# A change to a kernel

A Trainium2 kernel in Tile for eight cores. Each change is traced through the code before it is run; then its result is given, and at the end why.

## The inputs

From the reference program:

~~~python
kernel_name = 'mk_macaron_d1_jaxref_r8_b718cc'
~~~

The reference program's inputs, by name, type and shape, before any split over the cores:

~~~text
L0_attn_x: bfloat16 [8, 256, 128]
L0_attn_W_q: bfloat16 [128, 128]
L0_attn_W_k: bfloat16 [128, 128]
L0_attn_W_v: bfloat16 [128, 128]
L0_attn_W_o: bfloat16 [128, 128]
L0_ffn_gate_w: bfloat16 [8, 128]
L0_ffn_shared_gate: bfloat16 [256, 128]
L0_ffn_shared_up: bfloat16 [256, 128]
L0_ffn_shared_down: bfloat16 [128, 256]
L0_ffn_r_gate: bfloat16 [8, 256, 128]
L0_ffn_r_up: bfloat16 [8, 256, 128]
L0_ffn_r_down: bfloat16 [8, 128, 256]
~~~

## The kernel

This version passes the check below.

~~~python
import math
import numpy as np
from concourse import mybir
A = mybir.AluOpType
F = mybir.ActivationFunctionType
X = mybir.AxisListType.X
BF = mybir.dt.bfloat16
F16 = mybir.dt.float16
F32 = mybir.dt.float32
U32 = mybir.dt.uint32
H = 128
NE = 8
EPS = 1e-5
SAFE = (70.0 * 8.0**0.5) ** 2
GROUPS = [list(range(8))]
ET = mybir.EngineType
def input_shard_spec():
    return {"L0_attn_x": (("core_a", "core_b", "hbm"), None, None)}
def _tables():
    import ml_dtypes
    d = np.arange(H) % 8
    freq = np.exp(-math.log(10000.0) * (2.0 * (d // 2)) / 8.0)
    col = np.arange(256)
    pos = 2 * (col % 128) + col // 128
    ang = freq[:, None] * pos[None, :]
    c = np.cos(ang)
    s = np.sin(ang) * np.where(d % 2 == 0, -1.0, 1.0)[:, None]
    sc = 8.0**-0.25
    cs = np.stack([c * sc, c * sc, s * sc, s * sc], axis=1).reshape(H, 4 * 256)
    i = np.arange(H)
    ident = np.eye(H)
    swap = np.eye(H)[i ^ 1]
    block = (i[:, None] // 8 == i[None, :] // 8).astype(np.float64)
    idt = np.concatenate([ident, swap, block], axis=1)
    bf = (idt.astype(ml_dtypes.bfloat16), cs.astype(ml_dtypes.bfloat16))
    jm = np.zeros((H, 4))
    for j in range(4):
        jm[:, j] = (np.arange(H) % 32) // 8 == j
    f32 = np.concatenate([np.arange(H)[:, None], np.zeros((H, 1)), jm, np.zeros((H, 2))], axis=1)
    f32[:, 6:8] = -0.5
    return bf, f32.astype(np.float32)
class Ctx:
    pass
def kernel(tc, ins, outs):
    nc = tc.nc
    V, S, P, T = nc.vector, nc.scalar, nc.gpsimd, nc.tensor
    out = outs[0]
    bf_np, f32_np = _tables()
    id_d = nc.inline_tensor(bf_np[0], name="mk_const_id")
    cb_d = nc.inline_tensor(bf_np[1], name="mk_const_cs")
    cf_d = nc.inline_tensor(f32_np, name="mk_const_f32")
    with tc.sbuf_pool(name="w", bufs=1) as wp:
        k = Ctx()
        def wt(name, shape, dt=BF):
            return wp.tile(shape, dt, name=name)
        k.x = wt("x", [128, 2, H])
        idt = wt("idt", [128, 384])
        cb = wt("cb", [128, 1024])
        cf = wt("cf", [128, 8], F32)
        gw = wt("gw", [8, H])
        sgn = wt("sgn", [128, 2, 128])
        sun = wt("sun", [128, 2, 128])
        sdn = wt("sdn", [128, 256])
        wn = wt("wn", [128, 4, 128])
        sgT = wt("sgT", [128, 1, 256])
        suT = wt("suT", [128, 1, 256])
        sdT = wt("sdT", [128, 2, 128])
        rgT = wt("rgT", [128, 1, 2048])
        ruT = wt("ruT", [128, 1, 2048])
        rdT = wt("rdT", [128, 2, 1024])
        wT = wt("wT", [128, 4, 128])
        xin = ins["L0_attn_x"][:, :, :].rearrange("b t h -> (b t) h")
        nc.sync.dma_start(out=k.x[:], in_=xin.rearrange("(p j) h -> p j h", j=2))
        def tr(t, ap):
            nc.sync.dma_start_transpose(out=t[:], in_=ap)
        tr(ruT, ins["L0_ffn_r_up"][:, :, :].rearrange("e f h -> (e f) h"))
        tr(rgT, ins["L0_ffn_r_gate"][:, :, :].rearrange("e f h -> (e f) h"))
        tr(rdT, ins["L0_ffn_r_down"][:, :, :].rearrange("e h f -> (e h) f"))
        nc.scalar.dma_start(out=idt[:], in_=id_d[:, :])
        nc.scalar.dma_start(out=gw[:], in_=ins["L0_ffn_gate_w"][:, :])
        P.dma_start(out=cf[:], in_=cf_d[:, :])
        nc.scalar.dma_start(out=sgn[:], in_=ins["L0_ffn_shared_gate"][:, :].rearrange("(f p) h -> p f h", p=128))
        nc.scalar.dma_start(out=sun[:], in_=ins["L0_ffn_shared_up"][:, :].rearrange("(f p) h -> p f h", p=128))
        nc.scalar.dma_start(out=sdn[:], in_=ins["L0_ffn_shared_down"][:, :])
        for i, w in enumerate("qkvo"):
            nc.sync.dma_start(out=wn[:, i], in_=ins["L0_attn_W_" + w][:, :])
        nc.sync.dma_start(out=cb[:], in_=cb_d[:, :])
        ident = idt[:, 0:128]
        swap = idt[:, 128:256]
        block = idt[:, 256:384]
        ctab = cb[:, 0:512].rearrange("p (a t) -> p a t", a=2)
        stab = cb[:, 512:1024].rearrange("p (a t) -> p a t", a=2)
        iotap = cf[:, 0:1]
        jmask = cf[:, 2:6]
        mhalf = cf[:, 6:8]
        wqT, wkT, wvT, woT = (wT[:, i] for i in range(4))
        junk = wt("junk", [128, 512])
        V.memset(junk[:], 0.0)
        ones = wt("ones", [128, 128])
        V.memset(ones[:], 1.0)
        vaug = wt("vaug", [128, 2, 16, 9])
        V.memset(vaug[:], 1.0)
        iota = wt("iota", [128, 1024], F16)
        P.iota(iota[:], pattern=[[1, 1024]], base=0, channel_multiplier=0, allow_small_or_imprecise_dtypes=True)
        gwT = wt("gwT", [128, 8])
        nsg = wt("nsg", [128, 8], F32)
        gwc = wt("gwc", [8, 128], F32)
        gws = wt("gws", [8, 1], F32)
        gwn = wt("gwn", [8, 2, 128])
        gwT2 = wt("gwT2", [128, 2, 8])
        wog = wt("wog", [128, 2, 8])
        wsw = wt("wsw", [128, 2, 128])
        m8b = wt("m8b", [128, 2, 8], F32)
        ixb_ = wt("ixb_", [128, 2, 8], U32)
        def warm(dst, n):
            for _ in range(n):
                T.matmul(dst, lhsT=ident, rhs=junk[:], start=True, stop=True, skip_group_check=True)
        def stats(sp, xt, n):
            st = sp.tile([128, 2, 6], F32, name=f"st{n}")
            mv = sp.tile([128, 2, 2], F32, name=f"mv{n}")
            rs = sp.tile([128, 2], F32, name=f"rs{n}")
            nmr = sp.tile([128, 2], F32, name=f"nmr{n}")
            ve = sp.tile([128, 2], F32, name=f"ve{n}")
            for j in range(2):
                V.bn_stats(st[:, j], xt[:, j])
            for j in range(2):
                V.bn_aggr(mv[:, j], st[:, j])
            V.tensor_scalar(ve[:], mv[:, :, 1], EPS, None, A.add)
            P.tensor_tensor(rs[:], ve[:], mhalf, A.pow)
            return mv, rs, nmr
        def normed(sp, xt, mv, rs, nmr, n):
            y = sp.tile([128, 2, H], BF, name=f"y{n}")
            V.scalar_tensor_tensor(nmr[:], mv[:, :, 0], -1.0, rs[:], A.mult, A.mult)
            for j in range(2):
                S.activation(y[:, j], xt[:, j], F.Identity, bias=nmr[:, j : j + 1], scale=rs[:, j : j + 1])
            return y
        def pick(lg, m8, ix):
            for j in range(2):
                V.max(m8[:, j], lg[:, j])
            for j in range(2):
                V.max_index(ix[:, j], m8[:, j], lg[:, j])
        def ffn(xt, n, out_dt):
            first = n == 1
            with tc.sbuf_pool(name=f"f{n}", bufs=1) as sp, tc.psum_pool(name=f"fp{n}", bufs=1, reuse_waits="tile") as pp:
                def ps(name, tag, shape, dt=F32):
                    bufs = {"misc": 1, "xe": 2, "gu": 4, "acc": 1}[tag]
                    return pp.tile(shape, dt, name=f"{name}{n}", tag=tag, bufs=bufs)
                def sb(name, shape, dt=BF):
                    return sp.tile(shape, dt, name=f"{name}{n}")
                acc = ps("acc", "acc", [128, 2, 256])
                accf = acc[:].rearrange("p j t -> p (j t)")
                if first:
                    m8, ix = sb("m8", [128, 2, 8], F32), sb("ix", [128, 2, 8], U32)
                    warm(accf, 5)
                    px = ps("px", "xe", [128, 2, 128], BF)
                    xT = sb("xT", [128, 2, 128])
                    for j in range(2):
                        T.transpose(px[:, j], xt[:, j], ident)
                    S.copy(xT[:], px[:])
                    pg = ps("pg", "misc", [128, 8], BF)
                    T.transpose(pg[:], gw[:], ident[0:8, 0:8])
                else:
                    m8, ix = m8b, ixb_
                mv, rs, nmr = stats(sp, xt, n)
                if first:
                    V.tensor_copy(gwT[:], pg[:])
                    lg = ps("lg", "gu", [128, 3, 8])
                    for j in range(2):
                        T.matmul(lg[:, j], lhsT=xT[:, j], rhs=gwT[:], start=True, stop=True)
                    T.matmul(lg[:, 2], lhsT=ones[:], rhs=gwT[:], start=True, stop=True)
                    L = sb("L", [128, 2, 8], F32)
                    V.tensor_scalar(nsg[:], lg[:, 2], -1.0, None, A.mult)
                    for j in range(2):
                        V.scalar_tensor_tensor(L[:, j], nsg[:], mv[:, j, 0:1], lg[:, j], A.mult, A.add)
                    pick(L, m8, ix)
                key = sb("key", [128, 2], F32)
                idf = sb("idf", [128, 2], F32)
                z = sb("z", [128, 2], F32)
                th = sb("th", [128, 2], F32)
                rss = sb("rss", [128, 2], F32)
                D = sb("D", [128, 2, 1024])
                V.tensor_scalar(key[:], ix[:, :, 0], 128.0, iotap, A.mult, A.add)
                def onehot(q, j):
                    c = slice(q * 512, q * 512 + 512)
                    V.tensor_scalar(D[:, j, c], iota[:, c], key[:, j : j + 1], None, A.is_equal)
                onehot(0, 0)
                onehot(0, 1)
                V.tensor_tensor(z[:], m8[:, :, 0], rs[:], A.mult)
                S.activation(th[:], z[:], F.Tanh, scale=0.5)
                y = normed(sp, xt, mv, rs, nmr, n)
                onehot(1, 0)
                onehot(1, 1)
                V.scalar_tensor_tensor(rss[:], th[:], 1.0, rs[:], A.add, A.mult)
                ys = sb("ys", [128, 2, H])
                for j in range(2):
                    V.tensor_scalar(ys[:, j], xt[:, j], mv[:, j, 0:1], rss[:, j : j + 1], A.subtract, A.mult)
                if first:
                    p1 = ps("p1", "gu", [128, 4, 128], BF)
                    for f in range(2):
                        T.transpose(p1[:, f], sgn[:, f], ident)
                        T.transpose(p1[:, 2 + f], sun[:, f], ident)
                    S.copy(sgT[:, 0], p1[:, 0:2].rearrange("p a b -> p (a b)"))
                    S.copy(suT[:, 0], p1[:, 2:4].rearrange("p a b -> p (a b)"))
                warm(accf, 4)
                pT = ps("pT", "misc", [128, 2, 128], BF)
                yT = sb("yT", [128, 2, 128])
                for j in range(2):
                    T.transpose(pT[:, j], y[:, j], ident)
                S.copy(yT[:], pT[:])
                yTf = yT[:].rearrange("p j t -> p (j t)")
                xe = sb("xe", [128, NE, 2, 128])
                def gather(q):
                    for j in range(2):
                        pe = ps("pe", "xe", [128, 4, 128])
                        T.matmul(pe[:], lhsT=ys[:, j], rhs=D[:, j, q * 512 : q * 512 + 512], start=True, stop=True)
                        dst = xe[:, q * 4 : q * 4 + 4, j]
                        if j == 0:
                            S.activation(dst, pe[:], F.Copy, scale=0.5)
                        else:
                            V.tensor_scalar(dst, pe[:], 0.5, None, A.mult)
                gather(0)
                gather(1)
                V.tensor_copy(idf[:], ix[:, :, 0])
                dg = sb("dg", [128, 2, 128])
                for j in range(2):
                    V.tensor_scalar(dg[:, j], ident, idf[:, j : j + 1], None, A.mult)
                gs = ps("gs", "gu", [128, 2, 256])
                us = ps("us", "gu", [128, 2, 256])
                for f in range(2):
                    T.matmul(gs[:, f], lhsT=sgT[:, 0, f * 128 : f * 128 + 128], rhs=yTf, start=True, stop=True)
                for f in range(2):
                    T.matmul(us[:, f], lhsT=suT[:, 0, f * 128 : f * 128 + 128], rhs=yTf, start=True, stop=True)
                ss = sb("ss", [128, 2, 256])
                us_ = sb("us_", [128, 2, 256])
                hs = sb("hs", [128, 2, 256])
                S.activation(ss[:], gs[:], F.Silu)
                S.copy(us_[:], us[:])
                P.tensor_tensor(hs[:], ss[:], us_[:], A.mult)
                def expand(w, f):
                    t = ps("r", "gu", [128, 256])
                    for e in range(NE):
                        c = e * 256 + f * 128
                        T.matmul(
                            t[:], lhsT=w[:, 0, c : c + 128], rhs=xe[:, e].rearrange("p j t -> p (j t)"),
                            start=(e == 0), stop=(e == NE - 1),
                        )
                    return t
                ixs = sb("ixs", [128, 256])
                M = sb("M", [128, NE, 256])
                h = sb("h", [128, 2, 256])
                sg = sb("sg", [128, 2, 256])
                hm = sb("hm", [128, NE, 2, 256])
                def down(w, lh, last=False):
                    for j in range(2):
                        T.matmul(
                            acc[:, j, 0:128], lhsT=lh[:, j * 128 : j * 128 + 128], rhs=w,
                            start=down.first, stop=last, skip_group_check=True,
                        )
                        down.first = False
                down.first = True
                order = [0, 1, 6, 2, 3, 4, 7, 5]
                pool_e = (6, 7)
                for f in range(2):
                    g = expand(rgT, f)
                    S.activation(sg[:, f], g[:], F.Silu)
                    if f == 0:
                        ixb = ps("ixb", "misc", [128, 2, 128])
                        for j in range(2):
                            T.matmul(ixb[:, j], lhsT=ones[:], rhs=dg[:, j], start=True, stop=True)
                        V.tensor_copy(ixs[:], ixb[:].rearrange("p j t -> p (j t)"))
                        for e in range(NE):
                            V.tensor_scalar(M[:, e], ixs[:], float(e), None, A.is_equal)
                    u = expand(ruT, f)
                    if f == 1:
                        if first:
                            prep_late(ps)
                        for fs in range(2):
                            down(sdT[:, fs], hs[:, fs])
                        for e in range(NE):
                            down(rdT[:, 0, e * 128 : e * 128 + 128], hm[:, e, 0])
                    V.tensor_tensor(h[:, f], sg[:, f], u[:], A.mult)
                    for e in order:
                        eng = P if e in pool_e else V
                        eng.tensor_tensor(hm[:, e, f], h[:, f], M[:, e], A.mult)
                for e in order:
                    down(rdT[:, 1, e * 128 : e * 128 + 128], hm[:, e, 1], e == order[-1])
                if first:
                    finish_late()
                xo = wt(f"xo{n}", [128, 2, H], out_dt)
                for j in range(2):
                    V.scalar_tensor_tensor(xo[:, j], acc[:, j, 0:128], 0.5, xt[:, j], A.mult, A.add)
            return xo
        late = {}
        def prep_sd(ps):
            pass
        def prep_late(ps):
            p2 = ps("p2", "xe", [128, 6, 128], BF)
            p3 = ps("p3", "xe", [128, 2, 128])
            for f in range(2):
                T.transpose(p2[:, f], sdn[:, f * 128 : f * 128 + 128], ident)
            for i in range(4):
                T.transpose(p2[:, 2 + i], wn[:, i], ident)
            for i in range(2):
                T.matmul(p3[:, i], lhsT=wn[:, i], rhs=swap, start=True, stop=True)
            S.copy(sdT[:], p2[:, 0:2])
            late.update(p2=p2, p3=p3)
        def finish_late():
            S.copy(wT[:], late["p2"][:, 2:6])
            S.copy(wsw[:], late["p3"][:])
        def gate_late(pp):
            V.tensor_reduce(gws[:], gw[:], X, A.add)
            V.tensor_scalar(gws[:], gws[:], 1.0 / H, None, A.mult)
            V.tensor_scalar(gwc[:], gw[:], gws[:], None, A.subtract)
            V.tensor_copy(gwn[:, 0], gwc[:])
            V.tensor_tensor(gwn[:, 1], gwc[:], gwn[:, 0], A.subtract)
            pg = pp.tile([128, 2, 8], BF, name="pg2", tag="m", bufs=2)
            for i in range(2):
                T.transpose(pg[:, i], gwn[:, i], ident[0:8, 0:8])
            V.tensor_copy(gwT2[:], pg[:])
            pw = pp.tile([128, 8], F32, name="pwog", tag="m", bufs=2)
            for i in range(2):
                T.matmul(pw[:], lhsT=wn[:, 3], rhs=gwT2[:, i], start=(i == 0), stop=(i == 1))
            V.tensor_copy(wog[:, 0], pw[:])
            V.tensor_tensor(wog[:, 1], pw[:], wog[:, 0], A.subtract)
        def attn(xt):
            n = 2
            with tc.sbuf_pool(name="at", bufs=1) as sp, tc.psum_pool(name="ap", bufs=1, reuse_waits="tile") as pp:
                def sb(name, shape, dt=BF):
                    return sp.tile(shape, dt, name=f"a_{name}")
                def ps(name, tag, shape, dt=F32):
                    return pp.tile(shape, dt, name=f"p_{name}", tag=tag, bufs={"s": 3, "m": 2}[tag])
                t1, t2, q, sq = (sb(nm, [128, 2, 256]) for nm in ("t1", "t2", "q", "sq"))
                km = sb("km", [128, 4, 256])
                E = sb("E", [128, 4, 4, 2, 256])
                a = sb("a", [128, 2, H])
                mv, rs, nmr = stats(sp, xt, n)
                y = normed(sp, xt, mv, rs, nmr, n)
                pT = ps("yT", "m", [128, 2, 128], BF)
                yT = sb("yT", [128, 2, 128])
                pab = ps("pab", "s", [128, 2, 2, 256])
                warm(pab[:, 0].rearrange("p a b -> p (a b)"), 3)
                for j in range(2):
                    T.transpose(pT[:, j], y[:, j], ident)
                    V.tensor_copy(yT[:, j], pT[:, j])
                yTf = yT[:].rearrange("p j t -> p (j t)")
                for i, w in enumerate((wqT, wkT)):
                    T.matmul(pab[:, 0, i], lhsT=w, rhs=yTf, start=True, stop=True)
                for i in range(2):
                    T.matmul(pab[:, 1, i], lhsT=wsw[:, i], rhs=yTf, start=True, stop=True)
                pv = ps("pv", "m", [128, 2, 128])
                for j in range(2):
                    T.matmul(pv[:, j], lhsT=yT[:, j], rhs=wvT, start=True, stop=True)
                S.activation(sq[:], pab[:, 0], F.Square)
                n2 = ps("n2", "m", [128, 2, 256])
                T.matmul(n2[:].rearrange("p a t -> p (a t)"), lhsT=block, rhs=sq[:].rearrange("p a t -> p (a t)"), start=True, stop=True)
                S.copy(vaug[:, :, :, 0:8], pv[:].rearrange("p j (h d) -> p j h d", d=8))
                V.tensor_tensor(t1[:], ctab, pab[:, 0], A.mult)
                V.tensor_tensor(t2[:], stab, pab[:, 1], A.mult)
                nm2 = sb("nm2", [128, 2], F32)
                pr = sb("pr", [128, 1], F32)
                bad = sb("bad", [128, 1])
                jms = sb("jms", [128, 4], F32)
                V.tensor_reduce(nm2[:], n2[:], X, A.max)
                V.tensor_tensor(q[:], t1[:], t2[:], A.add)
                V.tensor_tensor(pr[:], nm2[:, 0:1], nm2[:, 1:2], A.mult)
                V.scalar_tensor_tensor(jms[:], pr[:].broadcast_to([128, 4]), SAFE, jmask, A.is_le, A.mult)
                for j in range(4):
                    V.tensor_scalar(km[:, j], q[:, 1], jms[:, j : j + 1], None, A.mult)
                V.tensor_scalar(bad[:], pr[:], SAFE, None, A.is_le)
                o = ps("o", "m", [128, 2, 16, 9])
                begun = [True]
                def scores(j, gp):
                    st = ps("st", "s", [128, 2, 2, 256])
                    for i in range(2):
                        for gg in range(2):
                            r = 32 * (2 * gp + gg)
                            T.matmul(
                                st[:, gg, i], lhsT=km[r : r + 32, j, i * 128 : i * 128 + 128],
                                rhs=q[r : r + 32, 0], start=True, stop=True, tile_position=(r, 0),
                            )
                    S.activation(E[:, j, 2 * gp : 2 * gp + 2], st[:], F.Exp)
                def values(j, gp):
                    for gg in range(2):
                        g = 2 * gp + gg
                        for lt in range(2):
                            for i in range(2):
                                T.matmul(
                                    o[:, lt, 4 * g + j], lhsT=E[:, j, g, i, lt * 128 : lt * 128 + 128],
                                    rhs=vaug[:, i, 4 * g + j], start=begun[0], stop=(i == 1), skip_group_check=True,
                                )
                                begun[0] = False
                units = [(j, gp) for j in range(4) for gp in range(2)]
                for u in range(2):
                    scores(*units[u])
                hi = sb("xhi", [128, 2, 128])
                lo = sb("xlo", [128, 2, 128])
                xT = sb("xT", [128, 4, 128])
                flag = sb("flag", [1, 1], mybir.dt.int32)
                for u in range(8):
                    if u + 2 < 8:
                        scores(*units[u + 2])
                    if u == 0:
                        gate_late(pp)
                    if u == 2:
                        pf = ps("flag", "m", [1, 1])
                        T.matmul(pf[:], lhsT=bad[:], rhs=ones[:, 0:1], start=True, stop=True)
                        V.tensor_scalar(flag[:], pf[:], 128.0, None, A.subtract)
                    if u == 3:
                        V.tensor_copy(hi[:], xt[:])
                        V.tensor_tensor(lo[:], xt[:], hi[:], A.subtract)
                        px = ps("px", "m", [128, 4, 128], BF)
                        for j in range(2):
                            T.transpose(px[:, j], hi[:, j], ident)
                            T.transpose(px[:, 2 + j], lo[:, j], ident)
                        V.tensor_copy(xT[:], px[:])
                    values(*units[u])
                lg = ps("lg", "m", [128, 2, 8])
                lgf = [True]
                def lmm(j, lhsT, rhs, stop=False):
                    T.matmul(lg[:, j], lhsT=lhsT, rhs=rhs, start=lgf[0], stop=stop, skip_group_check=True)
                    lgf[0] = False
                for j in range(2):
                    lmm(j, xT[:, j], gwT2[:, 0])
                    lmm(j, xT[:, j], gwT2[:, 1])
                    lmm(j, xT[:, 2 + j], gwT2[:, 0])
                ri = sb("ri", [128, 2, 16], F32)
                V.reciprocal(ri[:], o[:, :, :, 8])
                V.tensor_tensor(
                    a[:].rearrange("p j (h d) -> p j h d", d=8), o[:, :, :, 0:8],
                    ri[:, :, :, None].broadcast_to([128, 2, 16, 8]), A.mult,
                )
                rv = nc.values_load(flag[:], min_val=-128, max_val=0)
                with tc.If(rv < 0):
                    exact(sb, ps, q, a)
                pT = ps("aT", "s", [128, 2, 128], BF)
                aT = sb("aT", [128, 2, 128])
                for j in range(2):
                    T.transpose(pT[:, j], a[:, j], ident)
                V.tensor_copy(aT[:], pT[:])
                po = ps("wo", "s", [128, 2, 128])
                for j in range(2):
                    T.matmul(po[:, j], lhsT=aT[:, j], rhs=woT, start=True, stop=True)
                for j in range(2):
                    lmm(j, aT[:, j], wog[:, 0])
                    lmm(j, aT[:, j], wog[:, 1], True)
                xo = wt("x2", [128, 2, H], F32)
                for j in range(2):
                    V.tensor_tensor(xo[:, j], xt[:, j], po[:, j], A.add)
                pick(lg, m8b, ixb_)
            return xo
        def exact(sb, ps, q, a):
            km = sb("xkm", [128, 4, 256])
            o = sb("xo", [128, 2, 16, 9], F32)
            nm = sb("xnm", [128, 1], F32)
            pr = sb("xpr", [128, 2, 128])
            prT = sb("xprT", [128, 2, 128])
            ri = sb("xri", [128, 2, 16], F32)
            for j in range(4):
                V.tensor_scalar(km[:, j], q[:, 1], jmask[:, j : j + 1], None, A.mult)
            for lt in range(2):
                for j in range(4):
                    for g in range(4):
                        hd = 4 * g + j
                        st = ps("xst", "s", [128, 256])
                        T.matmul(
                            st[:], lhsT=q[32 * g : 32 * g + 32, 0, lt * 128 : lt * 128 + 128],
                            rhs=km[32 * g : 32 * g + 32, j], start=True, stop=True, tile_position=(32 * g, 0),
                        )
                        V.tensor_reduce(nm[:], st[:], X, A.max, negate=True)
                        S.activation(pr[:], st[:].rearrange("p (i t) -> p i t", i=2), F.Exp, bias=nm[:])
                        pt = ps("xpt", "s", [128, 2, 128], BF)
                        for i in range(2):
                            T.transpose(pt[:, i], pr[:, i], ident)
                        V.tensor_copy(prT[:], pt[:])
                        po = ps("xpo", "s", [128, 9])
                        for i in range(2):
                            T.matmul(po[:], lhsT=prT[:, i], rhs=vaug[:, i, hd], start=(i == 0), stop=(i == 1))
                        V.tensor_copy(o[:, lt, hd], po[:])
            V.reciprocal(ri[:], o[:, :, :, 8])
            V.tensor_tensor(
                a[:].rearrange("p j (h d) -> p j h d", d=8), o[:, :, :, 0:8],
                ri[:, :, :, None].broadcast_to([128, 2, 16, 8]), A.mult,
            )
        with tc.manual_schedule(engines={ET.PE, ET.Activation, ET.DVE, ET.Pool}):
            x1 = ffn(k.x, 1, F32)
            x2 = attn(x1)
            x3 = ffn(x2, 3, BF)
            gate = P.nop()
        tc.hold_ready_signals(GROUPS, gate.ins)
        every = wt("every", [128, 8, 256])
        with tc.collective(replica_groups=GROUPS, shared_outs=[every[:]], sems=1) as cc:
            (recv,) = cc.sems
            cc.remote_dma_broadcast_einops(
                every[:], x3[:].rearrange("p j h -> p (j h)"), remote_sem=recv, repeat="R p f -> S p R f"
            )
            cc.wait_inc(recv, 16, acquire=[every[:]])
        nc.sync.dma_start(out=out[:, :, :].rearrange("r (p j) h -> p r (j h)", j=2), in_=every[:])
~~~

## The check

Each version is built for the chip and then run in the instruction-level simulator with its race detector on. The run must end, and the outputs must be finite and agree with the reference within bounds. A version can fail by a data race, a semaphore race, a deadlock, NaN or inf, wrong values, a read of memory that it has not written, or a refusal by the build. The simulator fills memory that was never written with NaN and refuses most reads of bytes that still belong to an earlier tile. Tile gives a tile its slot at its first write; tiles of one tag take their slots in the order in which the code first writes them, while other ready work may be reordered; a deadlock over slots is found when the kernel is built.

## Change 1, to the kernel above

~~~diff
--- before.py
+++ after.py
@@ -1,5 +1,6 @@
 import math
 import numpy as np
+import concourse.bass as bass
 from concourse import mybir
 A = mybir.AluOpType
 F = mybir.ActivationFunctionType
@@ -32,29 +33,27 @@
     swap = np.eye(H)[i ^ 1]
     block = (i[:, None] // 8 == i[None, :] // 8).astype(np.float64)
     idt = np.concatenate([ident, swap, block], axis=1)
-    bf = (idt.astype(ml_dtypes.bfloat16), cs.astype(ml_dtypes.bfloat16))
     jm = np.zeros((H, 4))
     for j in range(4):
         jm[:, j] = (np.arange(H) % 32) // 8 == j
-    f32 = np.concatenate([np.arange(H)[:, None], np.zeros((H, 1)), jm, np.zeros((H, 2))], axis=1)
-    f32[:, 6:8] = -0.5
-    return bf, f32.astype(np.float32)
+    cols = np.concatenate([np.arange(H)[:, None], np.zeros((H, 1)), jm, np.full((H, 2), -0.5)], axis=1)
+    idt = np.concatenate([idt, cols], axis=1)
+    return idt.astype(ml_dtypes.bfloat16), cs.astype(ml_dtypes.bfloat16)
 class Ctx:
     pass
 def kernel(tc, ins, outs):
     nc = tc.nc
     V, S, P, T = nc.vector, nc.scalar, nc.gpsimd, nc.tensor
     out = outs[0]
-    bf_np, f32_np = _tables()
-    id_d = nc.inline_tensor(bf_np[0], name="mk_const_id")
-    cb_d = nc.inline_tensor(bf_np[1], name="mk_const_cs")
-    cf_d = nc.inline_tensor(f32_np, name="mk_const_f32")
+    id_np, cs_np = _tables()
+    id_d = nc.inline_tensor(id_np, name="mk_const_id")
+    cb_d = nc.inline_tensor(cs_np, name="mk_const_cs")
     with tc.sbuf_pool(name="w", bufs=1) as wp:
         k = Ctx()
         def wt(name, shape, dt=BF):
             return wp.tile(shape, dt, name=name)
         k.x = wt("x", [128, 2, H])
-        idt = wt("idt", [128, 384])
+        idt = wt("idt", [128, 392])
         cb = wt("cb", [128, 1024])
         cf = wt("cf", [128, 8], F32)
         gw = wt("gw", [8, H])
@@ -77,8 +76,7 @@
         tr(rgT, ins["L0_ffn_r_gate"][:, :, :].rearrange("e f h -> (e f) h"))
         tr(rdT, ins["L0_ffn_r_down"][:, :, :].rearrange("e h f -> (e h) f"))
         nc.scalar.dma_start(out=idt[:], in_=id_d[:, :])
-        nc.scalar.dma_start(out=gw[:], in_=ins["L0_ffn_gate_w"][:, :])
-        P.dma_start(out=cf[:], in_=cf_d[:, :])
+        P.dma_start(out=gw[:], in_=ins["L0_ffn_gate_w"][:, :])
         nc.scalar.dma_start(out=sgn[:], in_=ins["L0_ffn_shared_gate"][:, :].rearrange("(f p) h -> p f h", p=128))
         nc.scalar.dma_start(out=sun[:], in_=ins["L0_ffn_shared_up"][:, :].rearrange("(f p) h -> p f h", p=128))
         nc.scalar.dma_start(out=sdn[:], in_=ins["L0_ffn_shared_down"][:, :])
@@ -92,10 +90,14 @@
         stab = cb[:, 512:1024].rearrange("p (a t) -> p a t", a=2)
         iotap = cf[:, 0:1]
         jmask = cf[:, 2:6]
-        mhalf = cf[:, 6:8]
+        mh = wt("mh", [128, 2], F32)
+        V.memset(mh[:], -0.5)
+        mhalf = mh[:]
         wqT, wkT, wvT, woT = (wT[:, i] for i in range(4))
         junk = wt("junk", [128, 512])
         V.memset(junk[:], 0.0)
+        preload = wt("preload", [128, 1], F32)
+        S.activation(preload[:], junk[:, 0:1], F.Silu)
         ones = wt("ones", [128, 128])
         V.memset(ones[:], 1.0)
         vaug = wt("vaug", [128, 2, 16, 9])
@@ -112,10 +114,13 @@
         wsw = wt("wsw", [128, 2, 128])
         m8b = wt("m8b", [128, 2, 8], F32)
         ixb_ = wt("ixb_", [128, 2, 8], U32)
-        def warm(dst, n):
+        def warm(dst, n, rhs=None):
             for _ in range(n):
-                T.matmul(dst, lhsT=ident, rhs=junk[:], start=True, stop=True, skip_group_check=True)
-        def stats(sp, xt, n):
+                T.matmul(
+                    dst, lhsT=junk[:, 0:128], rhs=junk[:] if rhs is None else rhs,
+                    start=True, stop=True, skip_group_check=True,
+                )
+        def stats(sp, xt, n, on_act=False):
             st = sp.tile([128, 2, 6], F32, name=f"st{n}")
             mv = sp.tile([128, 2, 2], F32, name=f"mv{n}")
             rs = sp.tile([128, 2], F32, name=f"rs{n}")
@@ -126,7 +131,11 @@
             for j in range(2):
                 V.bn_aggr(mv[:, j], st[:, j])
             V.tensor_scalar(ve[:], mv[:, :, 1], EPS, None, A.add)
-            P.tensor_tensor(rs[:], ve[:], mhalf, A.pow)
+            if on_act:
+                S.activation(nmr[:], ve[:], F.Ln)
+                S.activation(rs[:], nmr[:], F.Exp, scale=-0.5)
+            else:
+                P.tensor_tensor(rs[:], ve[:], mhalf, A.pow)
             return mv, rs, nmr
         def normed(sp, xt, mv, rs, nmr, n):
             y = sp.tile([128, 2, H], BF, name=f"y{n}")
@@ -159,10 +168,12 @@
                     S.copy(xT[:], px[:])
                     pg = ps("pg", "misc", [128, 8], BF)
                     T.transpose(pg[:], gw[:], ident[0:8, 0:8])
+                    warm(accf, 1)
                 else:
                     m8, ix = m8b, ixb_
                 mv, rs, nmr = stats(sp, xt, n)
                 if first:
+                    V.tensor_copy(cf[:], idt[:, 384:392])
                     V.tensor_copy(gwT[:], pg[:])
                     lg = ps("lg", "gu", [128, 3, 8])
                     for j in range(2):
@@ -179,15 +190,21 @@
                 th = sb("th", [128, 2], F32)
                 rss = sb("rss", [128, 2], F32)
                 D = sb("D", [128, 2, 1024])
-                V.tensor_scalar(key[:], ix[:, :, 0], 128.0, iotap, A.mult, A.add)
                 def onehot(q, j):
                     c = slice(q * 512, q * 512 + 512)
                     V.tensor_scalar(D[:, j, c], iota[:, c], key[:, j : j + 1], None, A.is_equal)
+                def gate_score():
+                    V.tensor_tensor(z[:], m8[:, :, 0], rs[:], A.mult)
+                    S.activation(th[:], z[:], F.Tanh, scale=0.5)
+                    return normed(sp, xt, mv, rs, nmr, n)
+                if first:
+                    y = gate_score()
+                V.tensor_scalar(key[:], ix[:, :, 0], 128.0, iotap, A.mult, A.add)
+                V.tensor_copy(idf[:], ix[:, :, 0])
                 onehot(0, 0)
                 onehot(0, 1)
-                V.tensor_tensor(z[:], m8[:, :, 0], rs[:], A.mult)
-                S.activation(th[:], z[:], F.Tanh, scale=0.5)
-                y = normed(sp, xt, mv, rs, nmr, n)
+                if not first:
+                    y = gate_score()
                 onehot(1, 0)
                 onehot(1, 1)
                 V.scalar_tensor_tensor(rss[:], th[:], 1.0, rs[:], A.add, A.mult)
@@ -195,13 +212,17 @@
                 for j in range(2):
                     V.tensor_scalar(ys[:, j], xt[:, j], mv[:, j, 0:1], rss[:, j : j + 1], A.subtract, A.mult)
                 if first:
-                    p1 = ps("p1", "gu", [128, 4, 128], BF)
+                    warm(accf, 3)
+                    p1 = ps("p1", "gu", [128, 6, 128], BF)
                     for f in range(2):
                         T.transpose(p1[:, f], sgn[:, f], ident)
                         T.transpose(p1[:, 2 + f], sun[:, f], ident)
+                        T.transpose(p1[:, 4 + f], sdn[:, f * 128 : f * 128 + 128], ident)
                     S.copy(sgT[:, 0], p1[:, 0:2].rearrange("p a b -> p (a b)"))
                     S.copy(suT[:, 0], p1[:, 2:4].rearrange("p a b -> p (a b)"))
-                warm(accf, 4)
+                    late["p1"] = p1
+                warm(accf, 3, D[:, 1, 0:512])
+                warm(accf, 2, D[:, 1, 512:1024])
                 pT = ps("pT", "misc", [128, 2, 128], BF)
                 yT = sb("yT", [128, 2, 128])
                 for j in range(2):
@@ -220,7 +241,6 @@
                             V.tensor_scalar(dst, pe[:], 0.5, None, A.mult)
                 gather(0)
                 gather(1)
-                V.tensor_copy(idf[:], ix[:, :, 0])
                 dg = sb("dg", [128, 2, 128])
                 for j in range(2):
                     V.tensor_scalar(dg[:, j], ident, idf[:, j : j + 1], None, A.mult)
@@ -264,6 +284,8 @@
                     g = expand(rgT, f)
                     S.activation(sg[:, f], g[:], F.Silu)
                     if f == 0:
+                        if first:
+                            S.copy(sdT[:], late["p1"][:, 4:6])
                         ixb = ps("ixb", "misc", [128, 2, 128])
                         for j in range(2):
                             T.matmul(ixb[:, j], lhsT=ones[:], rhs=dg[:, j], start=True, stop=True)
@@ -272,12 +294,10 @@
                             V.tensor_scalar(M[:, e], ixs[:], float(e), None, A.is_equal)
                     u = expand(ruT, f)
                     if f == 1:
-                        if first:
-                            prep_late(ps)
+                        for e in order:
+                            down(rdT[:, 0, e * 128 : e * 128 + 128], hm[:, e, 0])
                         for fs in range(2):
                             down(sdT[:, fs], hs[:, fs])
-                        for e in range(NE):
-                            down(rdT[:, 0, e * 128 : e * 128 + 128], hm[:, e, 0])
                     V.tensor_tensor(h[:, f], sg[:, f], u[:], A.mult)
                     for e in order:
                         eng = P if e in pool_e else V
@@ -285,43 +305,31 @@
                 for e in order:
                     down(rdT[:, 1, e * 128 : e * 128 + 128], hm[:, e, 1], e == order[-1])
                 if first:
-                    finish_late()
+                    prep_late(ps)
                 xo = wt(f"xo{n}", [128, 2, H], out_dt)
                 for j in range(2):
                     V.scalar_tensor_tensor(xo[:, j], acc[:, j, 0:128], 0.5, xt[:, j], A.mult, A.add)
             return xo
         late = {}
-        def prep_sd(ps):
-            pass
         def prep_late(ps):
-            p2 = ps("p2", "xe", [128, 6, 128], BF)
-            p3 = ps("p3", "xe", [128, 2, 128])
-            for f in range(2):
-                T.transpose(p2[:, f], sdn[:, f * 128 : f * 128 + 128], ident)
-            for i in range(4):
-                T.transpose(p2[:, 2 + i], wn[:, i], ident)
-            for i in range(2):
-                T.matmul(p3[:, i], lhsT=wn[:, i], rhs=swap, start=True, stop=True)
-            S.copy(sdT[:], p2[:, 0:2])
-            late.update(p2=p2, p3=p3)
-        def finish_late():
-            S.copy(wT[:], late["p2"][:, 2:6])
-            S.copy(wsw[:], late["p3"][:])
-        def gate_late(pp):
             V.tensor_reduce(gws[:], gw[:], X, A.add)
             V.tensor_scalar(gws[:], gws[:], 1.0 / H, None, A.mult)
             V.tensor_scalar(gwc[:], gw[:], gws[:], None, A.subtract)
             V.tensor_copy(gwn[:, 0], gwc[:])
             V.tensor_tensor(gwn[:, 1], gwc[:], gwn[:, 0], A.subtract)
-            pg = pp.tile([128, 2, 8], BF, name="pg2", tag="m", bufs=2)
+            p2 = ps("p2", "xe", [128, 4, 128], BF)
+            p3 = ps("p3", "xe", [128, 2, 128])
+            pg = ps("pg2", "misc", [128, 2, 8], BF)
+            for i in range(4):
+                T.transpose(p2[:, i], wn[:, i], ident)
+            for i in range(2):
+                T.matmul(p3[:, i], lhsT=wn[:, i], rhs=swap, start=True, stop=True)
             for i in range(2):
                 T.transpose(pg[:, i], gwn[:, i], ident[0:8, 0:8])
-            V.tensor_copy(gwT2[:], pg[:])
-            pw = pp.tile([128, 8], F32, name="pwog", tag="m", bufs=2)
-            for i in range(2):
-                T.matmul(pw[:], lhsT=wn[:, 3], rhs=gwT2[:, i], start=(i == 0), stop=(i == 1))
-            V.tensor_copy(wog[:, 0], pw[:])
-            V.tensor_tensor(wog[:, 1], pw[:], wog[:, 0], A.subtract)
+            S.activation(preload[:], ones[:, 0:1], F.Ln)
+            S.copy(wT[:], p2[:])
+            S.copy(wsw[:], p3[:])
+            S.copy(gwT2[:], pg[:])
         def attn(xt):
             n = 2
             with tc.sbuf_pool(name="at", bufs=1) as sp, tc.psum_pool(name="ap", bufs=1, reuse_waits="tile") as pp:
@@ -333,40 +341,47 @@
                 km = sb("km", [128, 4, 256])
                 E = sb("E", [128, 4, 4, 2, 256])
                 a = sb("a", [128, 2, H])
-                mv, rs, nmr = stats(sp, xt, n)
-                y = normed(sp, xt, mv, rs, nmr, n)
+                mv, rs, nmr = stats(sp, xt, n, on_act=True)
+                pab = [ps(f"pab{i}", "s", [128, 2, 256]) for i in range(2)]
+                junkp = pab[0][:].rearrange("p a b -> p (a b)")
+                pw = ps("wog", "m", [128, 8])
                 pT = ps("yT", "m", [128, 2, 128], BF)
                 yT = sb("yT", [128, 2, 128])
-                pab = ps("pab", "s", [128, 2, 2, 256])
-                warm(pab[:, 0].rearrange("p a b -> p (a b)"), 3)
+                y = sb("y", [128, 2, H])
+                warm(junkp, 5)
+                for i in range(2):
+                    T.matmul(pw[:], lhsT=wn[:, 3], rhs=gwT2[:, i], start=(i == 0), stop=(i == 1))
+                V.tensor_copy(wog[:, 0], pw[:])
+                V.tensor_tensor(wog[:, 1], pw[:], wog[:, 0], A.subtract)
+                for j in range(2):
+                    V.tensor_scalar(y[:, j], xt[:, j], mv[:, j, 0:1], rs[:, j : j + 1], A.subtract, A.mult)
+                warm(junkp, 5)
                 for j in range(2):
                     T.transpose(pT[:, j], y[:, j], ident)
-                    V.tensor_copy(yT[:, j], pT[:, j])
+                V.tensor_copy(yT[:], pT[:])
                 yTf = yT[:].rearrange("p j t -> p (j t)")
                 for i, w in enumerate((wqT, wkT)):
-                    T.matmul(pab[:, 0, i], lhsT=w, rhs=yTf, start=True, stop=True)
+                    T.matmul(pab[0][:, i], lhsT=w, rhs=yTf, start=True, stop=True)
                 for i in range(2):
-                    T.matmul(pab[:, 1, i], lhsT=wsw[:, i], rhs=yTf, start=True, stop=True)
+                    T.matmul(pab[1][:, i], lhsT=wsw[:, i], rhs=yTf, start=True, stop=True)
                 pv = ps("pv", "m", [128, 2, 128])
                 for j in range(2):
                     T.matmul(pv[:, j], lhsT=yT[:, j], rhs=wvT, start=True, stop=True)
-                S.activation(sq[:], pab[:, 0], F.Square)
+                S.activation(sq[:], pab[0][:], F.Square)
                 n2 = ps("n2", "m", [128, 2, 256])
                 T.matmul(n2[:].rearrange("p a t -> p (a t)"), lhsT=block, rhs=sq[:].rearrange("p a t -> p (a t)"), start=True, stop=True)
                 S.copy(vaug[:, :, :, 0:8], pv[:].rearrange("p j (h d) -> p j h d", d=8))
-                V.tensor_tensor(t1[:], ctab, pab[:, 0], A.mult)
-                V.tensor_tensor(t2[:], stab, pab[:, 1], A.mult)
+                V.tensor_tensor(t2[:], stab, pab[1][:], A.mult)
+                V.tensor_tensor(t1[:], ctab, pab[0][:], A.mult)
                 nm2 = sb("nm2", [128, 2], F32)
-                pr = sb("pr", [128, 1], F32)
-                bad = sb("bad", [128, 1])
-                jms = sb("jms", [128, 4], F32)
+                safe = sb("safe", [128, 1], F32)
+                safeb = sb("safeb", [128, 1])
                 V.tensor_reduce(nm2[:], n2[:], X, A.max)
                 V.tensor_tensor(q[:], t1[:], t2[:], A.add)
-                V.tensor_tensor(pr[:], nm2[:, 0:1], nm2[:, 1:2], A.mult)
-                V.scalar_tensor_tensor(jms[:], pr[:].broadcast_to([128, 4]), SAFE, jmask, A.is_le, A.mult)
+                V.tensor_scalar(safe[:], nm2[:, 0:1], nm2[:, 1:2], SAFE, A.mult, A.is_le)
                 for j in range(4):
-                    V.tensor_scalar(km[:, j], q[:, 1], jms[:, j : j + 1], None, A.mult)
-                V.tensor_scalar(bad[:], pr[:], SAFE, None, A.is_le)
+                    V.tensor_scalar(km[:, j], q[:, 1], jmask[:, j : j + 1], safe[:], A.mult, A.mult)
+                V.tensor_copy(safeb[:], safe[:])
                 o = ps("o", "m", [128, 2, 16, 9])
                 begun = [True]
                 def scores(j, gp):
@@ -378,7 +393,12 @@
                                 st[:, gg, i], lhsT=km[r : r + 32, j, i * 128 : i * 128 + 128],
                                 rhs=q[r : r + 32, 0], start=True, stop=True, tile_position=(r, 0),
                             )
-                    S.activation(E[:, j, 2 * gp : 2 * gp + 2], st[:], F.Exp)
+                    if (j, gp) == (3, 1):
+                        for gg in range(2):
+                            S.activation(E[:, j, 2 * gp + gg], st[:, gg], F.Exp)
+                        S.activation(preload[:], junk[:, 0:1], F.Silu)
+                    else:
+                        S.activation(E[:, j, 2 * gp : 2 * gp + 2], st[:], F.Exp)
                 def values(j, gp):
                     for gg in range(2):
                         g = 2 * gp + gg
@@ -400,14 +420,13 @@
                     if u + 2 < 8:
                         scores(*units[u + 2])
                     if u == 0:
-                        gate_late(pp)
+                        V.tensor_copy(hi[:], xt[:])
+                        V.tensor_tensor(lo[:], xt[:], hi[:], A.subtract)
                     if u == 2:
                         pf = ps("flag", "m", [1, 1])
-                        T.matmul(pf[:], lhsT=bad[:], rhs=ones[:, 0:1], start=True, stop=True)
+                        T.matmul(pf[:], lhsT=safeb[:], rhs=ones[:, 0:1], start=True, stop=True)
                         V.tensor_scalar(flag[:], pf[:], 128.0, None, A.subtract)
                     if u == 3:
-                        V.tensor_copy(hi[:], xt[:])
-                        V.tensor_tensor(lo[:], xt[:], hi[:], A.subtract)
                         px = ps("px", "m", [128, 4, 128], BF)
                         for j in range(2):
                             T.transpose(px[:, j], hi[:, j], ident)
@@ -443,39 +462,38 @@
                 for j in range(2):
                     lmm(j, aT[:, j], wog[:, 0])
                     lmm(j, aT[:, j], wog[:, 1], True)
+                junkp = ps("warm", "s", [128, 2, 256])
+                warm(junkp[:].rearrange("p a b -> p (a b)"), 6)
                 xo = wt("x2", [128, 2, H], F32)
                 for j in range(2):
                     V.tensor_tensor(xo[:, j], xt[:, j], po[:, j], A.add)
                 pick(lg, m8b, ixb_)
             return xo
         def exact(sb, ps, q, a):
-            km = sb("xkm", [128, 4, 256])
+            kh = sb("xkh", [128, 256])
             o = sb("xo", [128, 2, 16, 9], F32)
             nm = sb("xnm", [128, 1], F32)
             pr = sb("xpr", [128, 2, 128])
             prT = sb("xprT", [128, 2, 128])
             ri = sb("xri", [128, 2, 16], F32)
-            for j in range(4):
-                V.tensor_scalar(km[:, j], q[:, 1], jmask[:, j : j + 1], None, A.mult)
-            for lt in range(2):
-                for j in range(4):
-                    for g in range(4):
-                        hd = 4 * g + j
-                        st = ps("xst", "s", [128, 256])
+            with tc.For_i(0, 16) as hd:
+                V.tensor_tensor(kh[:], q[:, 1], block[:, bass.ds(hd * 8, 1)].broadcast_to([128, 256]), A.mult)
+                for lt in range(2):
+                    st = ps("xst", "s", [128, 256])
+                    T.matmul(st[:], lhsT=q[:, 0, lt * 128 : lt * 128 + 128], rhs=kh[:], start=True, stop=True)
+                    V.tensor_reduce(nm[:], st[:], X, A.max, negate=True)
+                    S.activation(pr[:], st[:].rearrange("p (i t) -> p i t", i=2), F.Exp, bias=nm[:])
+                    pt = ps("xpt", "s", [128, 2, 128], BF)
+                    for i in range(2):
+                        T.transpose(pt[:, i], pr[:, i], ident)
+                    V.tensor_copy(prT[:], pt[:])
+                    po = ps("xpo", "s", [128, 9])
+                    for i in range(2):
                         T.matmul(
-                            st[:], lhsT=q[32 * g : 32 * g + 32, 0, lt * 128 : lt * 128 + 128],
-                            rhs=km[32 * g : 32 * g + 32, j], start=True, stop=True, tile_position=(32 * g, 0),
+                            po[:], lhsT=prT[:, i], rhs=vaug[:, i, bass.ds(hd, 1), :].rearrange("p a d -> p (a d)"),
+                            start=(i == 0), stop=(i == 1),
                         )
-                        V.tensor_reduce(nm[:], st[:], X, A.max, negate=True)
-                        S.activation(pr[:], st[:].rearrange("p (i t) -> p i t", i=2), F.Exp, bias=nm[:])
-                        pt = ps("xpt", "s", [128, 2, 128], BF)
-                        for i in range(2):
-                            T.transpose(pt[:, i], pr[:, i], ident)
-                        V.tensor_copy(prT[:], pt[:])
-                        po = ps("xpo", "s", [128, 9])
-                        for i in range(2):
-                            T.matmul(po[:], lhsT=prT[:, i], rhs=vaug[:, i, hd], start=(i == 0), stop=(i == 1))
-                        V.tensor_copy(o[:, lt, hd], po[:])
+                    V.tensor_copy(o[:, lt, bass.ds(hd, 1), :].rearrange("p a d -> p (a d)"), po[:])
             V.reciprocal(ri[:], o[:, :, :, 8])
             V.tensor_tensor(
                 a[:].rearrange("p j (h d) -> p j h d", d=8), o[:, :, :, 0:8],
~~~

### Trace

1. Hunks, in order.
   - Import of `bass`. `_tables` appends eight columns to `idt` in bf16, so `idt` becomes [128, 392]. The `cf_d` DMA is gone and `gw` moves to the Pool queue.
   - `mh`, `preload` and a Silu on `junk` are new. `warm` takes zero weights and an optional `rhs`.
   - `stats` gains `on_act` (Ln, then Exp).
   - ffn: `cf` is copied from `idt`, `gate_score` is split out, `idf` moves earlier, `p1` grows to six blocks (tag gu), `D` feeds `warm`, the `sdT` copy moves, the `down` order changes, and `prep_late` moves after the downs (tags xe, misc).
   - attn: `pab` becomes two tiles (s), `pw` is first on tag m, `y` is made on VectorE, `safe`/`safeb` replace `pr`/`bad`/`jms`, the last Exp is split, and a trailing `warm` tile is added (s).
   - `exact` becomes a `For_i` with dynamic slices.

2. Constants. `cols` holds 0..127, zero, four 0/1 columns and -0.5. Integers to 127 fit bf16's 8 significand bits, so nothing rounds. Who writes `cf` before `iotap` is read? `V.tensor_copy(cf[:], idt[:, 384:392])` stands under `if first`, ahead of the `key` line on the same engine, with Tile tracking the dependency. `jmask` is read in `attn`, later still. `mhalf` is `mh`, written by `V.memset(mh[:], -0.5)` before Pool's pow. All bytes have a writer.

3. `warm`. Can 0 times something become NaN? `junk` is memset to 0. `D[:, 1, 0:512]` is written by `onehot(0, 1)` and `D[:, 1, 512:1024]` by `onehot(1, 1)`, both before the calls; values are 0 or 1. The result is zero in `acc`, with 512 fp32 filling exactly one bank.

4. `acc` accumulation. The new first `down` is `rdT[:, 0, 0:128]` with `hm[:, 0, 0]`, j=0, start=True. As the Trainium skill's PSUM page states, this clears the bits of the whole bank, so j=1 at columns 256..383 overwrites on its first matmul although start is False. Routed, then shared, then f=1 terms add. `hm[:, e, 0]` was written in the f=0 trip and `hs` by Pool earlier; both have writers.

5. Tag gu, 4 slots, n=1: lg, p1, gs, us, g0, u0, g1, u1. `p1` is 6*128*2 = 1536 bytes, under a bank. It is now held until `S.copy(sdT[:], late["p1"][:, 4:6])`. Could u0 wait on a slot whose release waits on u0? g0 takes lg's slot, free after `nsg` and `L`. ScalarE's order is Silu of gs, copy of us, Silu of g0, copy of sdT; none needs u0. So u0 gets a slot even if rotation insists on p1's. With n=3 there is no lg or p1. No cycle arises.

6. Writers and readers in `gate_score`. `rs`, `m8`, `mv` exist before `z`. In n=1 the call precedes `key`; `rss` waits for `th`, which needs only `z`. `idf` is copied from `ix` before `dg`. `y` is assigned in both branches.

7. `prep_late`. VectorE computes `gwn`; TensorE transposes wn into p2 (1 KiB), multiplies into p3 (1 KiB), and transposes `gwn` into pg2. Tag xe (2): the four `pe` tiles are drained by the gather copies, so p2 and p3 fit. Tag misc (1): ixb is released by the `ixs` copy in f=0. `wT` gets p2's four blocks, `wsw` p3, `gwT2` pg2, all on ScalarE before attn uses them. Each transposed output keeps even unit-step runs.

8. attn tag m, 2 slots, in first-write order: pw, pT, pv, n2, o, pf, px, lg. pw is drained by the two `wog` operations; pT by the yT copy; pv by the vaug copy; n2 by `nm2`. o then stays; pf is drained by `flag`, px by `xT`, then lg takes that slot while o holds the other. Does pw precede pT on TensorE? The pw matmuls stand before the transposes. VectorE does `wog` before `y`, and pw needs only `gwT2` from ScalarE, which precedes Ln there. No cycle.

9. Tag s, 3 slots of two banks (st is 4 KiB): pab0, pab1, st0, then st1 and st2 once pab0 is drained by sq and t1 and pab1 by t2. Trailing tiles aT, wo, warm occupy three slots; warm is never read and needs no reader. 6 + 2 = 8 banks.

10. Statistics by Ln and Exp. `nmr` is scratch here: attn no longer calls `normed`. `ve` is at least 1e-5, so Ln is finite. The Trainium skill gives Exp about 165 ULP, negligible beside bf16 `y`. The subtract and multiply scalars `mv[:, j, 0:1]` and `rs` are both fp32, and two pointer scalars must share one dtype.

11. Safety mask. `safe` = (n2q*n2k <= SAFE), then `km` = k*jmask*safe, again two fp32 scalars; this equals the former product. `safeb` sums to 128 when all are safe, so flag is 0. Negative only if some head is unsafe, as before.

12. Unit (3,1): gg=0 and 1 write `E[:, 3, 2]` and `E[:, 3, 3]`, each [128,2,256] from `st[:, gg]`. Coverage is complete. `preload` is only a sink.

13. `exact`. hd=0: `block` column 0 is 1 on partitions 0..7; hd=7: column 56, partitions 56..63; hd=15: column 120, partitions 120..127. `kh` is k masked to one head, so the full-K matmul gives that head's scores. `vaug[:, i, hd]` starts at 18*hd bytes, element-aligned; `o` gets nine fp32. Six s tiles per trip over three slots are each drained in order: st by max and Exp, pt by prT, po by o. Does an `o` first written inside the loop survive to the reciprocal? Its pool is outside the loop and Tile tracks its accesses; whether the builder accepts `For_i` inside `If` here is not decided by any printed line. All sixteen heads and both lt are written.

14. DMA. `gw` on the Pool queue is a plain copy, no cast shown; its consumers are tracked. `idt` rows are 784 bytes on both sides.

15. Weighing. No data race, slot cycle or unwritten read appears. The riskiest new accesses are `late["p1"]` held across the gu rotation, closed by ScalarE's order before u0, and the dynamic loop in `exact`, whose indices close by arithmetic while its build acceptance stays the residual risk. The forecast is a pass.

Verdict before the run: it passes the check (chance of passing: 77 in 100).

### Result

The version passed the check.

## Why change 1 passed

A near version read memory that it had not written, or went out of bounds:

~~~text
concourse.bass_interp.WorkerFailure: Worker process crashed during simulation: 1 (exit code 1), 2 (exit code 1), 3 (exit code 1), 4 (exit code 1), 5 (exit code 1), 6 (exit code 1), 7 (exit code 1), 8 (exit code 1)
Worker 1 raised RuntimeError: Attempt to read data for sbuf tensor cf_100 (id: 9) accessed memory that's uninitialized
(The other workers' errors are in this exception's `raised`, and on stderr.)
~~~

From that version to this one:

~~~diff
--- before.py
+++ after.py
@@ -91,5 +91,7 @@
         iotap = cf[:, 0:1]
         jmask = cf[:, 2:6]
-        mhalf = cf[:, 6:8]
+        mh = wt("mh", [128, 2], F32)
+        V.memset(mh[:], -0.5)
+        mhalf = mh[:]
         wqT, wkT, wvT, woT = (wT[:, i] for i in range(4))
         junk = wt("junk", [128, 512])
~~~

The easiest place to break was the read of the half exponent. This change drops `P.dma_start(out=cf[:], in_=cf_d[:, :])`, so `cf` is now first written by `V.tensor_copy(cf[:], idt[:, 384:392])`. That line stands after `mv, rs, nmr = stats(sp, xt, n)`. Inside `stats`, for n=1, `on_act` is False and `P.tensor_tensor(rs[:], ve[:], mhalf, A.pow)` runs.

With `mhalf = cf[:, 6:8]` that read precedes the only write in program order, so Tile has no earlier writer for it to wait on. The near version was refused with "sbuf tensor cf_100 (id: 9) accessed memory that's uninitialized". The message names only the tile, but the reader is this pow: the other readers of `cf`, `iotap` in `key` and `jmask` in `attn`, come after the copy, and the repair that passed changes only where `mhalf` is stored.

The passing version separates the exponent: `V.memset(mh[:], -0.5)` fills `mh` before any call of `ffn`, and `mhalf = mh[:]`. In the kernel before the change, the DMA into `cf` stood ahead of every call of `ffn` and protected the same read.

The rule, that unwritten memory may as a rule not be read, comes from the statement of the check and the message. No run shows the chip's behaviour (not run).

The trace in hindsight. The forecast was right. Step 2 decided it: it asked who writes `cf` before each reader and noted that `mhalf` is `mh`, "written by `V.memset(mh[:], -0.5)` before Pool's pow". It did not say that leaving `mhalf` in `cf` would have put the read before the copy, and step 15 ranked `late["p1"]` and the loop in `exact` as riskiest instead. The result settles step 13's open doubt that the build accepts `For_i` inside `tc.If`; it does not show that the arm was executed.

To carry over. When an early load of a constants tile is replaced by a later on-chip copy, check every slice of that tile for a reader that stands before the copy in program order, including readers inside helper functions such as `stats`.
